# A change to a kernel

A Trainium2 kernel in Tile for eight cores. Each change is traced through the code before it is run; then its result is given, and at the end why.

## The inputs

From the reference program:

~~~python
kernel_name = 'mk_macaron_d1_jaxref_r4_72aa84'
~~~

The reference program's inputs, by name, type and shape, before any split over the cores:

~~~text
L0_attn_x: bfloat16 [8, 512, 512]
L0_attn_W_q: bfloat16 [512, 512]
L0_attn_W_k: bfloat16 [512, 128]
L0_attn_W_v: bfloat16 [512, 128]
L0_attn_W_o: bfloat16 [512, 512]
L0_ffn_w_gate: bfloat16 [512, 2048]
L0_ffn_w_up: bfloat16 [512, 2048]
L0_ffn_w_down: bfloat16 [2048, 512]
~~~

## The kernel

This version passes the check below.

~~~python
import numpy as np
import concourse.bass as bass
from concourse import mybir
BF = mybir.dt.bfloat16
F16 = mybir.dt.float16
F32 = mybir.dt.float32
I16 = mybir.dt.int16
U16 = mybir.dt.uint16
Alu = mybir.AluOpType
Act = mybir.ActivationFunctionType
AX = mybir.AxisListType.X
D, S, I = 512, 512, 2048
EPS = 1e-5
def input_shard_spec():
    return {"L0_attn_x": (("core_a", "core_b", "hbm"), None, None)}
def _tables():
    half = 16
    freqs = 1.0 / 10000.0 ** (np.arange(half, dtype=np.float32) / half)
    ang = np.arange(S, dtype=np.float32)[:, None] * freqs[None, :]
    cos, sin = np.cos(ang).astype(np.float32), np.sin(ang).astype(np.float32)
    c = np.zeros((32, S), np.float32)
    s = np.zeros((32, S), np.float32)
    c[0::2], c[1::2] = cos.T, cos.T
    s[0::2], s[1::2] = -sin.T, sin.T
    swap = np.zeros((128, 128), np.float32)
    for i in range(128):
        swap[i, i ^ 1] = 1.0
    r = np.float32(32.0 ** -0.25)
    return np.tile(c, (4, 1)) * r, np.tile(s, (4, 1)) * r, swap, np.eye(128, dtype=np.float32)
def kernel(tc, ins, outs):
    nc = tc.nc
    x_in = ins["L0_attn_x"]
    out = outs[0]
    V, A, G, PE = nc.vector, nc.scalar, nc.gpsimd, nc.tensor
    const = tc.sbuf_pool(name="const", bufs=1)
    work = tc.sbuf_pool(name="work", bufs=2)
    psum = tc.psum_pool(name="psum", bufs=1)
    with const as cp, work as wp, psum as pp:
        head = tc.manual_schedule()
        head.__enter__()
        xb = [cp.tile([128, D], BF, name=f"xb{t}") for t in range(4)]
        xr = x_in[0].rearrange("(t p) d -> t p d", p=128)
        ctab, stab, swapm, eye = _tables()
        ident = cp.tile([128, 128], F16, name="ident")
        swp = cp.tile([128, 128], F16, name="swp")
        cos_t = cp.tile([128, S], F16, name="cos_t")
        sin_t = cp.tile([128, S], F16, name="sin_t")
        wg = [cp.tile([128, 4, 512], BF, name=f"wg{b}") for b in range(4)]
        wu = [cp.tile([128, 4, 512], BF, name=f"wu{b}") for b in range(4)]
        wd = [cp.tile([128, 4, 512], BF, name=f"wd{b}") for b in range(4)]
        wq = cp.tile([128, 4, 512], BF, name="wq")
        wk = cp.tile([128, 4, 128], BF, name="wk")
        wv = cp.tile([128, 4, 128], BF, name="wv")
        wo = cp.tile([128, 4, 512], BF, name="wo")
        gr = ins["L0_ffn_w_gate"].rearrange("(k p) i -> p k i", p=128)
        ur = ins["L0_ffn_w_up"].rearrange("(k p) i -> p k i", p=128)
        dr = ins["L0_ffn_w_down"].rearrange("(b p j) h -> b p j h", p=128, j=4)
        def ld_g(e, b):
            e.dma_start(out=wg[b][:], in_=gr[:, :, b * 512:(b + 1) * 512])
        def ld_u(e, b):
            e.dma_start(out=wu[b][:], in_=ur[:, :, b * 512:(b + 1) * 512])
        def ld_d(e, b):
            e.dma_start(out=wd[b][:], in_=dr[b])
        def ld_w(e, dst, name):
            e.dma_start(out=dst[:], in_=ins[name].rearrange("(k p) i -> p k i", p=128))
        sy, sc = nc.sync, nc.scalar
        sy.dma_start(out=xb[0][:], in_=xr[0])
        sc.dma_start(out=xb[1][:], in_=xr[1])
        G.dma_start(out=ident[:], in_=nc.inline_tensor(eye, name="eye_c")[:, :])
        ld_g(sy, 0)
        ld_u(sc, 0)
        sy.dma_start(out=xb[2][:], in_=xr[2])
        sy.dma_start(out=xb[3][:], in_=xr[3])
        ld_g(sy, 1)
        ld_u(sy, 1)
        ld_d(sy, 0)
        ld_g(sy, 2)
        ld_u(sy, 2)
        ld_d(sy, 1)
        ld_g(sy, 3)
        ld_u(sy, 3)
        ld_d(sy, 2)
        ld_d(sy, 3)
        ld_w(sy, wk, "L0_attn_W_k")
        ld_w(sy, wq, "L0_attn_W_q")
        ld_w(sy, wv, "L0_attn_W_v")
        ld_w(sy, wo, "L0_attn_W_o")
        G.dma_start(out=swp[:], in_=nc.inline_tensor(swapm, name="swap_c")[:, :])
        G.dma_start(out=cos_t[:], in_=nc.inline_tensor(ctab, name="cos_c")[:, :])
        G.dma_start(out=sin_t[:], in_=nc.inline_tensor(stab, name="sin_c")[:, :])
        two_eye = cp.tile([128, 128], BF, name="two_eye")
        G.dma_start(out=two_eye[:], in_=nc.inline_tensor(2.0 * eye, name="eye2_c")[:, :])
        nhalf = cp.tile([128, 1], F32, name="nhalf")
        G.memset(nhalf[:], -0.5)
        warm = cp.tile([128, 1], F32, name="warm")
        A.activation(warm[:], nhalf[:], Act.Silu)
        vv = cp.tile([128, 4, 4, 33], F16, name="vv")
        turn = [0]
        def bank(tag="sa"):
            return pp.tile([128, 512], F32, name="sa", tag="sa", bufs=6)
        def bank2():
            turn[0] = (turn[0] + 1) % 3
            tag = "sb" if turn[0] == 0 else "sa"
            return [bank(tag), bank(tag)]
        def acc_tile(i, shape):
            return pp.tile(shape, F32, name=f"acc{i}", tag=f"acc{i}", bufs=1)
        def ln_stats(src):
            st = wp.tile([128, 6], F32, name="bnst", tag="bnst", bufs=3)
            V.bn_stats(st[:], src)
            return src, st
        def ln_rstd(sv):
            src, st = sv
            mv = wp.tile([128, 2], F32, name="bnmv", tag="bnmv", bufs=3)
            rs = wp.tile([128, 2], F32, name="bnrs", tag="bnrs", bufs=3)
            V.bn_aggr(mv[:], st[:])
            V.tensor_scalar(rs[:, 0:1], mv[:, 1:2], EPS, None, Alu.add)
            G.tensor_tensor(rs[:, 1:2], rs[:, 0:1], nhalf[:], Alu.pow)
            return src, mv, rs
        def ln_norm(sv):
            src, mv, rs = sv
            xn = wp.tile([128, D], F16, name="xn", tag="xn", bufs=3)
            V.tensor_scalar(xn[:], src, mv[:, 0:1], rs[:, 1:2], Alu.subtract, Alu.mult)
            return xn
        def ln_a(*srcs, eps=EPS):
            st = [ln_stats(x)[1] for x in srcs]
            mv = wp.tile([128, 2, 2], F32, name="bnmv2", tag="bnmv2", bufs=2)
            rs = wp.tile([128, 2, 2], F32, name="bnrs2", tag="bnrs2", bufs=2)
            for i in range(2):
                V.bn_aggr(mv[:, i, :], st[i][:])
            V.tensor_scalar(rs[:, 0, :], mv[:, :, 1], eps, None, Alu.add)
            G.tensor_tensor(rs[:, 1, :], rs[:, 0, :], nhalf[:].to_broadcast([128, 2]), Alu.pow)
            return [ln_norm((x, mv[:, i, :], rs[:, :, i])) for i, x in enumerate(srcs)]
        def t_tile(tag="sa"):
            return pp.tile([128, 4, 128], F16, name="tp", tag="sa" if tag == "sb" else tag, bufs=1 if tag == "acc0" else 6)
        def ln_b(xn, dstT, t, tag="sa"):
            tp = t_tile(tag)
            for k in range(4):
                PE.transpose(tp[:, k, :], xn[:, k * 128:(k + 1) * 128], ident[:])
            A.copy(dstT[:, :, t * 128:(t + 1) * 128], tp[:])
        class Ffn:
            def __init__(self, xT, c0, n, tanh=False):
                self.xT, self.c0, self.n, self.tanh = xT, c0, n, tanh
                self.s, self.hs = {}, {}
            def mm(self, ps, w, b, j0, js):
                n = self.n
                lw = w[b][:].rearrange("p k (c j) -> p k j c", j=4)
                for j in js:
                    for k in range(4):
                        PE.matmul(ps[:, j * n:(j + 1) * n], lhsT=lw[:, k, j0 + j, :],
                                  rhs=self.xT[:, k, self.c0:self.c0 + n], start=(k == 0), stop=(k == 3))
            def gu(self, b):
                n, J = self.n, 512 // self.n
                s16 = wp.tile([128, 4, n], F16, name="s16", tag="s16", bufs=3)
                u16 = wp.tile([128, 4, n], F16, name="u16", tag="u16", bufs=2)
                for j0 in range(0, 4, J):
                    gp, up = bank2()
                    self.mm(gp, wg, b, j0, range(J))
                    A.activation(s16[:, j0:j0 + J, :], gp[:].rearrange("p (j n) -> p j n", j=J), Act.Silu)
                    self.mm(up, wu, b, j0, range(J))
                    A.copy(u16[:, j0:j0 + J, :], up[:].rearrange("p (j n) -> p j n", j=J))
                self.s[b] = s16, u16
            def gu_steps(self, b):
                n = self.n
                s16 = wp.tile([128, 4, n], F16, name="s16", tag="s16", bufs=3)
                u16 = wp.tile([128, 4, n], F16, name="u16", tag="u16", bufs=2)
                self.s[b] = s16, u16
                gp = bank("sb")
                gv = gp[:].rearrange("p (j n) -> p j n", j=4)
                self.mm(gp, wg, b, 0, (0, 1))
                yield 1
                self.mm(gp, wg, b, 0, (2, 3))
                if self.tanh:
                    t16 = wp.tile([128, 4, n], F16, name="t16", tag="t16", bufs=1)
                    g16 = wp.tile([128, 4, n], F16, name="g16", tag="g16", bufs=1)
                    self.t16 = t16
                    A.activation(t16[:], gv, Act.Tanh, scale=0.5)
                    A.copy(g16[:], gv)
                    V.tensor_scalar(t16[:], t16[:], 1.0, None, Alu.add)
                    G.tensor_tensor(t16[:], t16[:], g16[:], Alu.mult)
                else:
                    A.activation(s16[:], gv, Act.Silu)
                yield 1
                up = bank("sb")
                self.mm(up, wu, b, 0, (0, 1))
                yield 1
                self.mm(up, wu, b, 0, (2, 3))
                A.copy(u16[:], up[:].rearrange("p (j n) -> p j n", j=4))
                if self.tanh:
                    G.tensor_tensor(s16[:], t16[:], u16[:], Alu.mult)
                yield 1
            def sp(self, b, hmul=None):
                for _ in self.sp_steps(b, hmul):
                    pass
            def sp_steps(self, b, hmul=None):
                n = self.n
                s16, u16 = self.s.pop(b)
                if self.tanh:
                    h = s16
                else:
                    h = wp.tile([128, 4, n], F16, name="h", tag="h", bufs=2)
                    V.tensor_tensor(h[:], s16[:], u16[:], Alu.mult)
                ab = wp.tile([128, 7, n], F16, name="ab", tag="ab", bufs=2)
                V.tensor_single_scalar(ab[:, 0:4, :].bitcast(U16), h[:].bitcast(U16), 0x7FFF, Alu.bitwise_and)
                V.tensor_scalar(ab[:, 4:7, :].bitcast(I16), ab[:, 0:3, :].bitcast(I16), 1, None, Alu.add)
                yield 1
                mx = wp.tile([128, 2, 2, n], F16, name="mx", tag="mx", bufs=1)
                V.tensor_tensor(mx[:, 0], ab[:, 2:5:2, :], ab[:, 3:6:2, :], Alu.max)
                V.tensor_tensor(mx[:, 1], ab[:, 2:5:2, :], ab[:, 3:6:2, :], Alu.min)
                yield 1
                th = wp.tile([128, 2, 2, n], F16, name="th", tag="th", bufs=1)
                a0 = ab[:, 1:5, :]
                pr = bass.AP(a0.tensor, a0.offset, [list(a0.ap[0]), [2 * n, 2], [3 * n, 2], [1, n]])
                def bc(i):
                    return mx[:, i].unsqueeze(2).to_broadcast([128, 2, 2, n])
                V.tensor_tensor(th[:], pr, bc(0), Alu.min)
                yield 1
                V.tensor_tensor(th[:], th[:], bc(1), Alu.max)
                mk = wp.tile([128, 4, n], F16, name="mk", tag="mk", bufs=2)
                V.tensor_tensor(mk[:], ab[:, 0:4, :], th[:].rearrange("p a b n -> p (a b) n"), Alu.is_ge)
                hs = wp.tile([128, 4, n], F16, name="hs", tag="hs", bufs=4)
                (hmul or G).tensor_tensor(hs[:], mk[:], h[:], Alu.mult)
                self.hs[b] = hs
                yield 1
            def dn(self, b, accs, res=None):
                hs = self.hs.pop(b)
                for tt, acc in enumerate(accs):
                    if b == 0 and res is not None:
                        PE.matmul(acc[:], lhsT=two_eye[:], rhs=res[tt][:], start=True, stop=False)
                    for j in range(4):
                        PE.matmul(acc[:], lhsT=hs[:, j, tt * 128:(tt + 1) * 128], rhs=wd[b][:, j, :],
                                  start=(b == 0 and j == 0 and res is None), stop=(b == 3 and j == 3))
        x1 = [cp.tile([128, D], F16, name=f"x1_{t}") for t in range(4)]
        x2 = [cp.tile([128, D], F32, name=f"x2_{t}") for t in range(4)]
        xT1 = cp.tile([128, 4, S], F16, name="xT1")
        xT2 = cp.tile([128, 4, S], F16, name="xT2")
        xT3 = xT1
        qT = [cp.tile([128, S], F16, name=f"qT{m}") for m in range(4)]
        kz = [cp.tile([128, S], F16, name=f"kz{g}") for g in range(4)]
        def rope_proj(dst, lw, c0):
            n = 256
            ps = bank()
            for k in range(4):
                PE.matmul(ps[:, 0:n], lhsT=lw(k), rhs=xT2[:, k, c0:c0 + n], start=(k == 0), stop=(k == 3))
            q16 = wp.tile([128, n], F16, name="q16", tag="q16", bufs=4)
            A.copy(q16[:], ps[:, 0:n])
            return q16, dst, c0
        def rope_fin(st):
            q16, dst, c0 = st
            n = 256
            ps = bank("sb")
            PE.matmul(ps[:, 0:n], lhsT=swp[:], rhs=q16[:], start=True, stop=True)
            t1 = wp.tile([128, n], F16, name="t1", tag="t1", bufs=2)
            t2 = wp.tile([128, n], F16, name="t2", tag="t2", bufs=2)
            G.tensor_tensor(t1[:], q16[:], cos_t[:, c0:c0 + n], Alu.mult)
            if dst is None and c0 > 0:
                V.tensor_tensor(t2[:], ps[:, 0:n], sin_t[:, c0:c0 + n], Alu.mult)
                for g in range(4):
                    r = slice(32 * g, 32 * g + 32)
                    V.tensor_tensor(kz[g][r, c0:c0 + n], t1[r, :], t2[r, :], Alu.add)
                return
            A.copy(t2[:], ps[:, 0:n])
            G.tensor_tensor(t2[:], t2[:], sin_t[:, c0:c0 + n], Alu.mult)
            if dst is None:
                G.tensor_tensor(t2[:], t2[:], t1[:], Alu.add)
                for g in range(4):
                    r = slice(32 * g, 32 * g + 32)
                    A.copy(kz[g][r, c0:c0 + n], t2[r, :])
            else:
                G.tensor_tensor(dst[:, c0:c0 + n], t1[:], t2[:], Alu.add)
        def k_proj(half):
            return rope_proj(None, lambda k: wk[:, k, :], half * 256)
        def q_proj(half, m):
            return rope_proj(qT[m], lambda k: wq[:, k, m * 128:(m + 1) * 128], half * 256)
        def v_proj(t):
            ps = bank()
            for k in range(4):
                PE.matmul(ps[:, 0:128], lhsT=xT2[:, k, t * 128:(t + 1) * 128], rhs=wv[:, k, :], start=(k == 0), stop=(k == 3))
            A.copy(vv[:, t, :, 0:32], ps[:, 0:128].rearrange("p (g d) -> p g d", g=4))
        def two():
            return [acc_tile(i, [128, 512]) for i in range(2)]
        def emit1(t0, acc):
            for i in range(2):
                V.scalar_tensor_tensor(x1[t0 + i][:], acc[i][:], 0.5, xb[t0 + i][:], Alu.mult, Alu.add)
            return ln_a(x1[t0][:], x1[t0 + 1][:])
        fa, fb = Ffn(xT1, 0, 256), Ffn(xT1, 256, 256)
        xn = ln_a(xb[0][:], xb[1][:])
        for t in range(2):
            ln_b(xn[t], xT1, t)
        fa.gu(0)
        xn = ln_a(xb[2][:], xb[3][:])
        for g in range(4):
            G.memset(kz[g][:], 0.0)
        G.memset(vv[:], 1.0)
        head.__exit__(None, None, None)
        fa.sp(0)
        for t in range(2):
            ln_b(xn[t], xT1, 2 + t)
        fa.gu(1)
        fa.sp(1)
        fa.gu(2)
        acc = two()
        fa.dn(0, acc)
        fa.sp(2)
        fa.gu(3)
        fa.dn(1, acc)
        fa.sp(3)
        fb.gu(0)
        fa.dn(2, acc)
        fb.sp(0)
        fb.gu(1)
        fa.dn(3, acc)
        xn = emit1(0, acc)
        fb.sp(1)
        fb.gu(2)
        acc = two()
        fb.dn(0, acc, xb[2:4])
        fb.sp(2)
        fb.gu(3)
        A.activation(warm[:], fb.s[3][0][:, 3, 255:256], Act.Exp)
        fb.dn(1, acc)
        for t in range(2):
            ln_b(xn[t], xT2, t)
        fb.sp(3, V)
        kp = k_proj(0)
        qp = [q_proj(0, m) for m in range(2)]
        fb.dn(2, acc)
        rope_fin(kp)
        v_proj(0)
        v_proj(1)
        with tc.manual_schedule(engines={mybir.EngineType.DVE, mybir.EngineType.Pool, mybir.EngineType.PE}):
            fb.dn(3, acc)
            xn = ln_a(acc[0][:], acc[1][:], eps=4.0 * EPS)
            for i in range(2):
                A.activation(x1[2 + i][:], acc[i][:], Act.Copy, scale=0.5)
            qp += [q_proj(0, m) for m in (2, 3)]
            rope_fin(qp[0])
            rope_fin(qp[1])
            for t in range(2):
                ln_b(xn[t], xT2, 2 + t)
            kp = k_proj(1)
            v_proj(2)
            rope_fin(kp)
            v_proj(3)
            rope_fin(qp[2])
            rope_fin(qp[3])
        pend, av, o16 = {}, {}, {}
        cur = {}
        AHEAD = 4
        def s_mm(i):
            t, m, g = i // 16, i // 4 % 4, i % 4
            ps = bank()
            PE.matmul(ps[:], lhsT=qT[m][:, t * 128:(t + 1) * 128], rhs=kz[g][:], start=True, stop=True)
            cur[i] = ps
        def score(i):
            t, m, g = i // 16, i // 4 % 4, i % 4
            if g == 0:
                cur["p"] = wp.tile([128, 4, 512], F16, name="p16", tag="p16", bufs=3)
                cur["n"] = wp.tile([128, 4], F32, name="nm", tag="nm", bufs=4)
            p16, nm, ps = cur["p"], cur["n"], cur.pop(i)
            V.tensor_reduce(nm[:, g:g + 1], ps[:], AX, Alu.max, negate=True)
            A.activation(p16[:, g, :], ps[:], Act.Exp, bias=nm[:, g:g + 1])
            if g == 3:
                pT = wp.tile([128, 16, 128], F16, name="pT", tag="pT", bufs=3)
                nc.sync.dma_start_transpose(pT[:], p16[:].rearrange("p g k -> p (g k)"))
                pend[t, m] = pT
        def av_steps(t, m):
            if m == 0:
                o16[t] = wp.tile([128, 16, 32], F16, name="o16", tag="o16", bufs=2)
            if m % 2 == 0:
                av[0] = acc_tile(1, [128, 8, 33])
            a = av[0]
            pT = pend.pop((t, m))
            for g in range(4):
                for kt in range(4):
                    PE.matmul(a[:, 4 * (m % 2) + g, :], lhsT=pT[:, 4 * g + kt, :], rhs=vv[:, kt, g, :],
                              start=(kt == 0), stop=(kt == 3))
                if g < 3:
                    yield 1
            if m % 2 == 1:
                rc = wp.tile([128, 8], F32, name="rc", tag="rc", bufs=2)
                V.reciprocal(rc[:], a[:, :, 32])
                V.tensor_tensor(o16[t][:, 4 * m - 4:4 * m + 4, :], a[:, :, 0:32],
                                rc[:].unsqueeze(2).to_broadcast([128, 8, 32]), Alu.mult)
            yield 1
        def fin_steps(t):
            tag = ("sb", "acc0", "sa", "sa")[t]
            tp = t_tile(tag)
            of = o16.pop(t)[:].rearrange("p h d -> p (h d)")
            for k in range(4):
                PE.transpose(tp[:, k, :], of[:, k * 128:(k + 1) * 128], ident[:])
            oT = wp.tile([128, 4, 128], F16, name="oT", tag="oT", bufs=2)
            A.copy(oT[:], tp[:])
            for _ in range(2 if t == 0 else 2):
                yield 1
            ps = acc_tile(0, [128, 512]) if tag == "acc0" else bank(tag)
            PE.matmul(ps[:], lhsT=ident[:], rhs=x1[t][:], start=True, stop=False)
            for k in range(4):
                PE.matmul(ps[:], lhsT=oT[:, k, :], rhs=wo[:, k, :], start=False, stop=(k == 3))
            for _ in range(1 if t == 0 else 1):
                yield 1
            sv = x2[t][:], ln_stats(ps[:])[1]
            A.copy(x2[t][:], ps[:])
            for _ in range(1 if t == 0 else 1):
                yield 1
            sv = ln_rstd(sv)
            for _ in range(1 if t == 0 else 1):
                yield 1
            xn = ln_norm(sv)
            for _ in range(2 if t == 0 else 1):
                yield 1
            ln_b(xn, xT3, t, "sa" if t else "sb")
        def q_steps(half, m):
            qp = q_proj(half, m)
            yield 1
            yield 1
            yield 1
            rope_fin(qp)
        yb = xb
        PIECES = [(0, 0, 512), (1, 0, 512), (2, 0, 512), (3, 0, 256), (3, 256, 256)]
        every = [cp.tile([128, 8, n], BF, name=f"every{i}") for i, (t, c, n) in enumerate(PIECES)]
        f2 = [Ffn(xT3, t * 128, 128, tanh=(t < 2)) for t in range(4)]
        acc2 = {}
        def emit2(p):
            t, c, n = PIECES[p]
            V.scalar_tensor_tensor(yb[t][:, c:c + n], acc2[p][:, 0:n], 0.25 if f2[t].tanh else 0.5,
                                   x2[t][:, c:c + n], Alu.mult, Alu.add)
        LAG = 2
        FIRST = 36
        live, spq, dnq, at = [], [], [], {}
        def start(sub, g):
            at.setdefault(sub, []).append(g)
        def dn_steps(i):
            t, b = divmod(i, 4)
            ps = [p for p in range(5) if PIECES[p][0] == t]
            if b == 0:
                for k, p in enumerate(ps):
                    acc2[p] = bank() if k else acc_tile(1 if t == 2 else 0, [128, 512])
            hs = f2[t].hs.pop(b)
            for p in ps:
                _, c, n = PIECES[p]
                for j in range(4):
                    PE.matmul(acc2[p][:, 0:n], lhsT=hs[:, j, :], rhs=wd[b][:, j, c:c + n],
                              start=(b == 0 and j == 0), stop=(b == 3 and j == 3))
                    if j % len(ps) == len(ps) - 1 and j < 3:
                        yield 1
                if b == 3:
                    emit2(p)
                    done.append(p)
                if p != ps[-1]:
                    yield 1
        done = []
        for s in range(16):
            start([11, 15, 19, 23, 27, 31, 35, 39, 43, 47, 51, 55, 59, 63, 67, 71][s], av_steps(s // 4, s % 4))
        for t in range(4):
            start([28, 44, 60, 76][t], fin_steps(t))
        for m in range(4):
            start([12, 17, 22, 26][m], q_steps(1, m))
        for u in range(16):
            start(FIRST + 4 * u, f2[u // 4].gu_steps(u % 4))
        sp_at = {FIRST + 4 * u + (8 if u < 8 else 4): u for u in range(7)}
        for u in range(7, 16):
            sp_at[FIRST + 4 * u + (7 if u == 7 else 5)] = u
        def run_sub(i):
            if i + AHEAD < 64:
                s_mm(i + AHEAD)
            if i < 64:
                score(i)
            live.extend(at.pop(i, []))
            if i in sp_at:
                u = sp_at.pop(i)
                spq.append((u, f2[u // 4].sp_steps(u % 4, V if u >= 8 else None)))
            for g in list(live):
                if not next(g, 0):
                    live.remove(g)
            for _ in range(len(spq)):
                u, g = spq[0]
                if not next(g, 0):
                    spq.pop(0)
                    dnq.append((i + 2 if u < 8 else i + 1 if u < 12 else FIRST + 64, dn_steps(u)))
                    if not spq:
                        break
            for _ in range(2 if i >= 72 and len(dnq) > 1 else 1):
                if dnq and dnq[0][0] <= i and not next(dnq[0][1], 0):
                    dnq.pop(0)
        OPEN = 70
        pool_order = tc.manual_schedule(engines={mybir.EngineType.Pool})
        step_order = tc.manual_schedule(engines={mybir.EngineType.PE, mybir.EngineType.DVE, mybir.EngineType.Activation})
        step_order.__enter__()
        for i in range(AHEAD):
            s_mm(i)
        for i in range(OPEN):
            if i == 36:
                step_order.__exit__(None, None, None)
            if i == 50:
                pool_order.__enter__()
            run_sub(i)
            if i == FIRST + 32:
                A.activation(warm[:], f2[1].t16[:, 3, 127:128], Act.Silu)
        orr = out.rearrange("r (t p) d -> t p r d", p=128)
        with tc.collective(replica_groups=[list(range(8))], shared_outs=[e[:] for e in every], sems=5) as cc:
            incs, got = {}, {}
            def send(p):
                t, c, n = PIECES[p]
                incs[p] = cc.remote_dma_broadcast_einops(every[p][:], yb[t][:, c:c + n], remote_sem=cc.sems[p], repeat="R p f -> S p R f")
            def recv(p):
                t, c, n = PIECES[p]
                cc.wait_inc(cc.sems[p], incs[p], acquire=[every[p][:]])
                nc.sync.dma_start(out=orr[t][:, :, c:c + n], in_=every[p][:])
            i = OPEN
            while at or live or spq or dnq or sp_at:
                run_sub(i)
                for p in done:
                    if p not in incs:
                        send(p)
                        got[p] = i + 5
                for p in list(got):
                    if got[p] <= i and p < 3:
                        recv(p)
                        got.pop(p)
                i += 1
            for p in sorted(got):
                recv(p)
        pool_order.__exit__(None, None, None)
~~~

## The check

Each version is built for the chip and then run in the instruction-level simulator with its race detector on. The run must end, and the outputs must be finite and agree with the reference within bounds. A version can fail by a data race, a semaphore race, a deadlock, NaN or inf, wrong values, a read of memory that it has not written, or a refusal by the build. The simulator fills memory that was never written with NaN and refuses most reads of bytes that still belong to an earlier tile. Tile gives a tile its slot at its first write; tiles of one tag take their slots in the order in which the code first writes them, while other ready work may be reordered; a deadlock over slots is found when the kernel is built. The race detector takes semaphore waits and drains, with what follows from them, as order. Queue order serves between TensorE's matmuls and transposes, except in the row-tile case below; on another engine it does not order a compute instruction's write after an earlier compute instruction's read, whatever the distance. It also counts as data races, when nothing orders them, two engines on one PSUM bank and 32-partition quadrant, reads included; two matmuls from different row tiles of one tiling mode into one bank and quadrant; and two Pool instructions in which different Q7 cores both read or both write the same 16 partitions, the cores being counted from each operand's start partition. A wait on an engine's compute instruction covers its earlier compute instructions. Most reads of SBUF or PSUM bytes last written under another tensor's name are refused, padding included.

## Change 1, to the kernel above

~~~diff
--- before.py
+++ after.py
@@ -374,9 +374,10 @@
                 for kt in range(4):
                     PE.matmul(a[:, 4 * (m % 2) + g, :], lhsT=pT[:, 4 * g + kt, :], rhs=vv[:, kt, g, :],
                               start=(kt == 0), stop=(kt == 3))
-                if g < 3:
+                if g < 3 and m != 3:
                     yield 1
             if m % 2 == 1:
+                yield 1
                 rc = wp.tile([128, 8], F32, name="rc", tag="rc", bufs=2)
                 V.reciprocal(rc[:], a[:, :, 32])
                 V.tensor_tensor(o16[t][:, 4 * m - 4:4 * m + 4, :], a[:, :, 0:32],
@@ -396,7 +397,7 @@
             PE.matmul(ps[:], lhsT=ident[:], rhs=x1[t][:], start=True, stop=False)
             for k in range(4):
                 PE.matmul(ps[:], lhsT=oT[:, k, :], rhs=wo[:, k, :], start=False, stop=(k == 3))
-            for _ in range(1 if t == 0 else 1):
+            for _ in range(2 if t == 0 else 1):
                 yield 1
             sv = x2[t][:], ln_stats(ps[:])[1]
             A.copy(x2[t][:], ps[:])
@@ -406,7 +407,7 @@
             for _ in range(1 if t == 0 else 1):
                 yield 1
             xn = ln_norm(sv)
-            for _ in range(2 if t == 0 else 1):
+            for _ in range(1 if t == 0 else 1):
                 yield 1
             ln_b(xn, xT3, t, "sa" if t else "sb")
         def q_steps(half, m):
@@ -425,7 +426,7 @@
             V.scalar_tensor_tensor(yb[t][:, c:c + n], acc2[p][:, 0:n], 0.25 if f2[t].tanh else 0.5,
                                    x2[t][:, c:c + n], Alu.mult, Alu.add)
         LAG = 2
-        FIRST = 36
+        FIRST = 35
         live, spq, dnq, at = [], [], [], {}
         def start(sub, g):
             at.setdefault(sub, []).append(g)
@@ -450,11 +451,11 @@
                     yield 1
         done = []
         for s in range(16):
-            start([11, 15, 19, 23, 27, 31, 35, 39, 43, 47, 51, 55, 59, 63, 67, 71][s], av_steps(s // 4, s % 4))
+            start([12, 16, 20, 24, 28, 32, 36, 39, 44, 48, 52, 55, 60, 64, 68, 71][s], av_steps(s // 4, s % 4))
         for t in range(4):
-            start([28, 44, 60, 76][t], fin_steps(t))
+            start([26, 42, 58, 74][t], fin_steps(t))
         for m in range(4):
-            start([12, 17, 22, 26][m], q_steps(1, m))
+            start([6, 10, 14, 18][m], q_steps(1, m))
         for u in range(16):
             start(FIRST + 4 * u, f2[u // 4].gu_steps(u % 4))
         sp_at = {FIRST + 4 * u + (8 if u < 8 else 4): u for u in range(7)}
~~~

### Trace

1. The hunks in order.
 - `av_steps`: for m == 3 the four g groups lose their yields, and for odd m a `yield 1` comes before `V.reciprocal`. Touches tag acc1, pT, o16.
 - `fin_steps`: t = 0 holds `ps` (tag sa) one sub longer and waits one sub less before `ln_b`.
 - `FIRST` 36 to 35: moves `gu_steps`, `sp_at`, `dn_steps` and the `warm` read.
 - Starts: av moves mostly one later, fin two earlier, q steps earlier (6, 10, 14, 18).

2. Is o16 complete before `o16.pop(t)`? For t = 0, av(0,3) starts at 24, does all 16 matmuls and yields. At 25 the reciprocal and multiply run, and fin(0) starts at 26. For t = 1 it is 39, 40, then 42. For t = 2, 55, 56, then 58. For t = 3, 71, 72, then 74. Every write is emitted before its transposes.

3. Does the late reciprocal lose its acc1 tile? av(0,1) starts at 16, yields at 16, 17, 18, then at 19 after g = 3; its reciprocal runs at 20. av(0,2) also starts at 20 and takes a new `acc_tile(1, ...)`. `live.extend` appends, so av(0,1) steps first, and its local `a` still names the old tile. Old reads precede the new first write in code, and the one slot is handed over by release. Subs 36, 52 and 68 repeat this.

4. Subs where two avs share acc1: at 39, av(1,2) does its g = 3 and then av(1,3) runs whole. Each group of four matmuls ends before the next `start=(kt == 0)`. The Trainium skill's PSUM page says first_mm clears bits but not data, so finished columns survive. Subs 55 and 71 are alike.

5. pT has three slots. pT(s) is written in `score` at sub 4s+3, so pT(3) is at sub 15. av(0,0) now starts at 12 and reads its g = 3 group at sub 15, but `score(15)` is emitted before `live` is stepped. So the transpose into the fourth pT is coded before the last read of the first. Could that corrupt or lock? The slot is released only after all accessors of pT(0), so the DMA waits for PE. The DMA is on sync, outside `step_order`'s engine set. The PE instructions up to that g = 3 group (s_mm(19) among them) need nothing from pT(3), whose reader is av(0,3) at 24. p16(6), first written on Activation at sub 24, waits for the transpose of p16(3), and that waits for nothing coded after sub 15. The chain runs backwards only, with no cycle. For m == 3 the reads are at 24, before pT(6) at 27.

6. q steps: `q_proj(1, 0)` at 6, `rope_fin` at 9; the last at 18 and 21. The first consumer is s_mm(32), emitted at sub 28. The calls do not overlap, so q16 (4) and t1, t2 (2) suffice. xT2 columns 256 to 511 were written before the loop.

7. Does f2[0] read xT3 too soon? fin(0): tp at 26, `ps` at 28, stats and copy at 30, rstd at 31, norm at 32, `ln_b` at 33. The first gate step is at 35. fin(1) ends at 48 against 51, fin(2) at 64 against 67, fin(3) at 80 against 83.

8. Banks: `bank()` always uses tag sa, six slots. At sub 29, s_mm(33) makes five score banks, and `ps` of fin(0) is the sixth. Sub 28's `score` needs only earlier work, so even a late release drains. At 35 the first gate bank enters while `step_order` is still open: five score banks plus one, and `score(35)` frees one. Its later half comes after the exit at 36; it needs only xT3 and weights.

9. acc0: fin(1) uses it at 42 and 44, copied out at 45. sp(0) starts at 43 and its generator ends at 47, so dn(0) is queued for 49. dn(3) ends near 64, before dn(4) near 65, and dnq is in order. acc1 for t = 2 begins near 77, after the reciprocal at 72.

10. Tails: `warm` reads `f2[1].t16` after sub 67; gu(7) ran at 63 to 66, so that tile is written. s16(u) is last used no later than FIRST+4u+11 and s16(u+3) written no earlier than FIRST+4u+13. Pool order from 50 places each Pool operation after its emitted producers. `done` already holds piece 0 at 70, and `send` handles it; `got` empties by the final loop. Semaphore count stays five.

11. Weighing: no fault is found. The riskiest new access is the g = 3 read of pT(s), coded after the write of pT(s+3); it is closed by release of the slot after all readers, with `nc.sync.dma_start_transpose` free to wait. The remaining doubt is a slot lock at build. The forecast is a pass.

Verdict before the run: it passes the check (chance of passing: 85 in 100).

### Result

The version passed the check.

## Why change 1 passed

A near version deadlocked:

~~~text
concourse.bass_interp.DeadlockException: Deadlock detected!
Tile acc1_1325 (needed by I-1326, InstMatmult from kernel.py::375) is waiting for a slot of tag 'acc1' (without tag= or offset=, a tile's tag is its name) of pool 'psum' (bufs=1); all of that tag's slots are held by acc1_1252.
Tile pT_1334 (needed by I-1335, InstDmaTransposeAnt from kernel.py::364) is waiting for a slot of tag 'pT' (without tag= or offset=, a tile's tag is its name) of pool 'work' (bufs=3); all of that tag's slots are held by pT_1187, pT_1237, pT_1280.
If the tiles on a line above must be live at the same time, raise bufs= for their tag or give some of them another tag.
[cut]
~~~

From that version to this one:

~~~diff
--- before.py
+++ after.py
@@ -375,5 +375,5 @@
                     PE.matmul(a[:, 4 * (m % 2) + g, :], lhsT=pT[:, 4 * g + kt, :], rhs=vv[:, kt, g, :],
                               start=(kt == 0), stop=(kt == 3))
-                if g < 3 and (t, m) != (0, 3):
+                if g < 3 and m != 3:
                     yield 1
             if m % 2 == 1:
@@ -452,7 +452,7 @@
         done = []
         for s in range(16):
-            start([12, 16, 20, 24, 28, 32, 34, 38, 42, 46, 50, 54, 58, 62, 66, 70][s], av_steps(s // 4, s % 4))
+            start([12, 16, 20, 24, 28, 32, 36, 39, 44, 48, 52, 55, 60, 64, 68, 71][s], av_steps(s // 4, s % 4))
         for t in range(4):
-            start([26, 43, 59, 75][t], fin_steps(t))
+            start([26, 42, 58, 74][t], fin_steps(t))
         for m in range(4):
             start([6, 10, 14, 18][m], q_steps(1, m))
~~~

The tight place is tag acc1: `bufs=1`, and a new tile every time `m % 2 == 0`. PE is in `step_order` until sub 36, so a new tile's first matmul must not come before the old tile's last matmul in PE order.

Here `av_steps(1, 1)` starts at 32, does its four g groups at 32 to 35, and runs its reciprocal and multiply at 36. The start list puts `av_steps(1, 2)` at 36, and `live` steps the older generator first. The new acc1 tile is therefore first written after all the old one's accesses.

The near version started s = 6 at 34. There `av_steps(1, 1)` still owed its g = 3 matmuls at 35 and its reciprocal at 36, while the new tile's first matmul stood at 34. That matmul waits for a slot whose release needs later PE work, and the kept order forbids moving that work forward. This fits "Tile acc1_1325 ... held by acc1_1252"; that these are the (1, 2) and (1, 0)/(1, 1) tiles is likely. The pT line is likely a consequence: pT(8), coded at sub 35, needs the slot of pT(5), which av(1, 1) has not finished reading.

The deciding rule, slot release after all accesses under a fixed engine order, comes from the code and the message.

On a chip. No chip run of this version is shown, and a pass in the simulator leaves that open.

The trace in hindsight. The forecast was right. Step 3 decided it: it ran av(0,1) from 16 to 20 against av(0,2) at 20, found old accesses ahead of the new tile's first write, and carried this to 36, 52 and 68. Recounting gives the same: g = 3 at 35, 51 and 67, reciprocal one sub later, just before the new tile.

Step 5's pT count also holds: pT(s+3) is coded at 4s+15, the sub of the last read at the latest. The pass settles the "slot lock at build" doubt left in step 11. Step 11 ranked pT riskiest, whereas the near version's cycle ran through acc1, which step 3 had closed.

To carry over. When generator start times move under a manual PE order, check for each one-slot tag that the old tile's last access, counted through every yield, is emitted before the new tile's first write.
